# A change to a kernel

A Trainium2 kernel in Tile for eight cores. Each change is traced through the code before it is run; then its result is given, and at the end why.

## The inputs

From the reference program:

~~~python
kernel_name = 'mk_adaln_d1_jaxref_r8_02c83b'
~~~

The reference program's inputs, by name, type and shape, before any split over the cores:

~~~text
L0_attn_x: bfloat16 [2, 512, 512]
L0_attn_wq: bfloat16 [512, 4096]
L0_attn_wk: bfloat16 [512, 1024]
L0_attn_wv: bfloat16 [512, 1024]
L0_attn_wo: bfloat16 [4096, 512]
L0_ffn_w12: bfloat16 [1024, 512]
L0_ffn_b12: bfloat16 [1024]
L0_ffn_w3: bfloat16 [512, 512]
L0_ffn_b3: bfloat16 [512]
L0_c: bfloat16 [2, 512]
L0_wmod: bfloat16 [512, 3072]
~~~

## The kernel

This version passes the check below.

~~~python
from contextlib import ExitStack
import numpy as np
import ml_dtypes
import concourse.bass as bass
import concourse.tile as tile
from concourse import mybir
from concourse.libnrt import (
    CoreAddress,
    get_dma_mask_from_physical,
    logical_to_physical_core_id,
)
BF = mybir.dt.bfloat16
F32 = mybir.dt.float32
ACT = mybir.ActivationFunctionType
OP = mybir.AluOpType
AX = mybir.AxisListType
ENG = mybir.EngineType
GROUP = ("core_b", "hbm")
ORDER = """
K1@0 K0@1 rawK1 m1K1 Q2@2 m2K1 rawK0 daK1 m2K0 Q1@0 dbK1 m1K0 rawQ2 daK0 m1Q2 Q0@1 dbK0 m2Q2 rawQ1 daQ2 m1Q1 Q5@2 dbQ2
m2Q1 rawQ0 daQ1 m2Q0 Q3@0 dbQ1 m1Q0 rawQ5 daQ0 m1Q5 Q6@1 m2Q5 dbQ0 rawQ3 daQ5 m1Q3 S022@0 m2Q3 dbQ5 Q4@2 rawQ6 tt022
daQ3 m1Q6 ex022 dbQ3 S012@1 m2Q6 S032@2 tt012 rawQ4 S011@0 gb daQ6 Q7@0 tt032 ex012 dbQ6 rc022 m2Q4 ex032 S031@1 pn022
rc012 m1Q4 S030@2 V3@1 tt011 rawQ7 pn012 rc032 tt030 daQ4 ex011 V1@2 ve3 pn032 m1Q7 S020@0 S033@2 ve1 rc011 tt031 V2@0
ex030 dbQ4 m2Q7 pn011 S131@1 ex031 rc030 tt033 daQ7 ve2 rc031 tt020 dbQ7 ex033 S112@2 tt131 pn031 S132@0 ex020 V0@1
rc033 tt132 pn030 ex131 S130@1 rc020 tt112 pn033 ex132 tt130 S133@0 S013@2 pn020 T031@0 ve0 rc131 tt133 ex130 Xtr
S023@1 go pn131 rc132 tt023 S010@0 ex133 M@2 pn132 rc130 tt013 ex023 te031 pn130 S111@1 T030@1 ex013 rc133 tt010 pn133
tt111 S021@2 Mag S120@0 te030 ex010 S110@1 T131@0 ex112 rc013 rc023 rc010 T130@1 tt021 pn013 ex111 pn023 tt110 W03@0
ex021 rc112 rc111 te131 pn010 ta130 pn112 S113@2 rc021 Msg T010@0 pn111 tt113 oe03 S101@1 Mm W13@1 pn021 tt101 ex113
Mb tt120 ex110 S123@2 rc113 S121@1 te010 oe13 pn113 S102@0 T020@1 ex120 rc110 tt102 W01@0 pn110 tt123 Ma S122@0 ex101
rc120 tt121 Mtr T110@0 pn120 ex123 rc101 tt122 S001@2 S100@1 O3@1 pn101 ex121 rc123 te110 pn123 ex122 rc121 tt001
pn121 te020 ex102 ex001 rc122 rc102 tt100 S002@0 pn122 oe01 S103@2 T021@0 rc001 tt002 S000@1 W11@2 tt103 ex100 pn001
te021 pn102 ex002 T121@1 tt000 rc100 S003@0 ex103 T120@0 rc002 pn100 te121 ex000 pn002 W02@0 rc103 tt003 oe11 te120
pn103 ex003 T100@1 rc000 W12@2 oe02 pn000 rc003 te100 pn003 W10@0 oe12 T000@0 O1@2 oe10 te000 pm3 G1 snd3 G2 G3 W00@2
G4 O2@0 G0 oe00 pm1 snd1 O0a@1 pm2 snd2 O0b@0 pm0 snd0 pm0b snd0b
"""
SWAP_BY_DMA = ('K0', 'K1', 'Q0', 'Q1', 'Q2', 'Q3', 'Q4', 'Q5', 'Q6', 'Q7')
NT = 512
HD = 128
def input_shard_spec():
    return {
        "L0_attn_x": ("core_a", None, None),
        "L0_attn_wq": (None, GROUP),
        "L0_attn_wk": (None, GROUP),
        "L0_attn_wv": (None, GROUP),
        "L0_attn_wo": (GROUP, None),
        "L0_c": ("core_a", None),
        "L0_ffn_w12": (("core_a", "core_b", "hbm"), None),
        "L0_ffn_w3": (("core_a", "core_b", "hbm"), None),
    }
def _rope_tables():
    theta, factor, hi_ff, lo_ff, orig = 500000.0, 8.0, 4.0, 1.0, 1024
    inv = 1.0 / theta ** (np.arange(0, HD, 2, dtype=np.float64) / HD)
    wavelen = 2.0 * np.pi / inv
    low_wl, high_wl = orig / lo_ff, orig / hi_ff
    smooth = (orig / wavelen - lo_ff) / (hi_ff - lo_ff)
    scaled = np.where(wavelen > low_wl, inv / factor, inv)
    mid = (wavelen <= low_wl) & (wavelen >= high_wl)
    scaled = np.where(mid, (1 - smooth) * inv / factor + smooth * inv, scaled).astype(np.float32)
    freqs = np.arange(NT, dtype=np.float32)[:, None] * scaled[None, :]
    cos, sin = np.cos(freqs).T, np.sin(freqs).T
    cos_t = np.concatenate([cos, cos], axis=0)
    sin_t = np.concatenate([sin, -sin], axis=0)
    return cos_t.astype(ml_dtypes.bfloat16), sin_t.astype(ml_dtypes.bfloat16)
def kernel(tc, ins, outs):
    nc = tc.nc
    x_d = ins["L0_attn_x"]
    wq_d, wk_d, wv_d, wo_d = (ins["L0_attn_w" + n] for n in "qkvo")
    w12_d, b12_d, w3_d, b3_d = (ins["L0_ffn_" + n] for n in ("w12", "b12", "w3", "b3"))
    c_d, wmod_d = ins["L0_c"], ins["L0_wmod"]
    out_d = outs[0]
    pid = nc.sync.partition_id()
    cos_np, sin_np = _rope_tables()
    eye = np.eye(128, dtype=ml_dtypes.bfloat16)
    tri = np.where(np.tril(np.ones((128, 128), dtype=bool)), 0.0, -1e30).astype(ml_dtypes.bfloat16)
    ca_np = np.concatenate([eye, np.roll(eye, 64, axis=1)], axis=1)
    cb_np = np.concatenate([cos_np, sin_np, tri], axis=1)
    ca_d = nc.inline_tensor(ca_np, name="consts_a")
    cb_d = nc.inline_tensor(cb_np, name="consts_b")
    with ExitStack() as st:
        cp = st.enter_context(tc.sbuf_pool(name="const", bufs=1))
        wp = st.enter_context(tc.sbuf_pool(name="work", bufs=3))
        psum = st.enter_context(tc.psum_pool(name="psum", bufs=1))
        early = ExitStack()
        ep = early.enter_context(tc.sbuf_pool(name="prologue", bufs=1))
        early.enter_context(tc.manual_schedule(engines={ENG.PE, ENG.SP, ENG.DVE, ENG.Activation, ENG.Pool}))
        def bank(kind, slot, name):
            if kind == "t":
                return psum.tile([128, 1024], BF, name=name, tag=f"t{slot}")
            return psum.tile([128, 512], F32, name=name, tag=f"{kind}{slot}")
        wz = cp.tile([128, 512], BF, name="wz")
        nc.vector.memset(wz[:], 0.0)
        def warm(n, slot):
            t = bank("s", slot, "warm")
            for _ in range(n):
                nc.tensor.matmul(t[:], lhsT=wz[:, 0:128], rhs=wz[:], start=True, stop=True)
        c_sb = cp.tile([128, 4], BF, name="c_sb")
        nc.gpsimd.dma_start(out=c_sb[:], in_=c_d[0].rearrange("(p k) -> p k", k=4))
        x_sb = ep.tile([128, 4, 512], BF, name="x_sb")
        for t, q in ((0, nc.sync), (1, nc.scalar), (2, nc.sync), (3, nc.sync)):
            q.dma_start(out=x_sb[:, t, :], in_=x_d[0][t * 128 : (t + 1) * 128, :])
        consts_a = cp.tile([128, 256], BF, name="consts_a")
        nc.scalar.dma_start(out=consts_a[:], in_=ca_d[:, :])
        ident, perm = consts_a[:, 0:128], consts_a[:, 128:256]
        wmod = ep.tile([128, 4, 1024], BF, name="wmod")
        wmod_v = wmod_d.rearrange("(p k) n -> p k n", k=4)
        for j, q in ((0, nc.sync), (1, nc.scalar)):
            q.dma_start(out=wmod[:, :, j * 512 : (j + 1) * 512], in_=wmod_v[:, :, j * 512 : (j + 1) * 512])
        w12_sb = ep.tile([128, 512], BF, name="w12_sb")
        nc.sync.dma_start(out=w12_sb[:], in_=w12_d[:, :])
        w3_sb = ep.tile([64, 512], BF, name="w3_sb")
        nc.sync.dma_start(out=w3_sb[:], in_=w3_d[:, :])
        wk = cp.tile([128, 4, 256], BF, name="wk")
        nc.sync.dma_start(out=wk[:], in_=wk_d.rearrange("(k p) n -> p k n", p=128))
        cs = cp.tile([128, 1024], BF, name="cs")
        nc.sync.dma_start(out=cs[:], in_=cb_d[:, 0:1024])
        cos_t, sin_t = cs[:, 0:512], cs[:, 512:1024]
        wq = [cp.tile([128, 4, 512], BF, name=f"wq{j}") for j in range(2)]
        wq_v = wq_d.rearrange("(k p) n -> p k n", p=128)
        nc.sync.dma_start(out=wq[0][:], in_=wq_v[:, :, 0:512])
        mask = cp.tile([128, 512], BF, name="mask")
        nc.gpsimd.memset(mask[:, 0:384], 0.0)
        nc.sync.dma_start(out=mask[:, 384:512], in_=cb_d[:, 1024:1152])
        wv = cp.tile([128, 4, 256], BF, name="wv")
        nc.sync.dma_start(out=wv[:], in_=wv_d.rearrange("(k p) n -> p k n", p=128))
        nc.sync.dma_start(out=wq[1][:], in_=wq_v[:, :, 512:1024])
        blk = pid % 4
        wmb = cp.tile([128, 4, 4, 128], BF, name="wmb")
        wo = cp.tile([128, 8, 512], BF, name="wo")
        b12 = cp.tile([128, 1024], BF, name="b12")
        nc.gpsimd.memset(b12[:], 0.0)
        b3 = cp.tile([128, 512], BF, name="b3")
        xm = cp.tile([128, 512], BF, name="xm")
        def load_gate_weights():
            nc.gpsimd.memset(wmb[0:1, 0, 0, 0:1], 0.0)
            for j, sec in enumerate((2, 5, 3, 4)):
                nc.sync.dma_start(out=wmb[:, :, j, :], in_=wmod_v[:, :, bass.ds(blk * 128 + sec * 512, 128)])
        def load_output_weights():
            nc.gpsimd.memset(wo[0:1, 0, 0:1], 0.0)
            nc.sync.dma_start(out=wo[:], in_=wo_d.rearrange("(h p) n -> p h n", p=128))
            nc.sync.dma_start(out=b12[0:1, :], in_=b12_d[:].unsqueeze(0))
            nc.sync.dma_start(out=b3[:], in_=b3_d[:].unsqueeze(0).broadcast_to([128, 512]))
            nc.sync.dma_start(out=xm[:], in_=x_d[0][bass.ds(blk * 128, 128), :])
        halves = cp.tile([128, 4], F32, name="halves")
        nc.gpsimd.memset(halves[:], -0.5)
        ones = cp.tile([128, 128], BF, name="ones")
        nc.gpsimd.memset(ones[:], 1.0)
        mean = cp.tile([128, 128], BF, name="mean")
        nc.gpsimd.memset(mean[:], 1.0 / 128)
        gath = [cp.tile([128, 2, 3, 256], BF, name=f"gath{p}") for p in range(2)]
        gath4 = cp.tile([128, 512], BF, name="gath4")
        stats = cp.tile([128, 4, 6], F32, name="stats")
        mv = cp.tile([128, 4, 2], F32, name="mv")
        rstd = cp.tile([128, 4], F32, name="rstd")
        xh = ep.tile([128, 4, 512], BF, name="xh")
        th = cp.tile([128, 4], F32, name="th")
        ch = cp.tile([128, 4], F32, name="ch")
        sc = cp.tile([128, 4], BF, name="sc")
        scb = cp.tile([128, 4, 128], BF, name="scb")
        mod1 = cp.tile([128, 8], F32, name="mod1")
        def rstd_pair(t0, between):
            for t in (t0, t0 + 1):
                nc.vector.bn_aggr(mv[:, t, :], stats[:, t, :])
            between()
            nc.vector.tensor_scalar(rstd[:, t0 : t0 + 2], mv[:, t0 : t0 + 2, 1], 1e-5, None, OP.add)
            nc.gpsimd.tensor_tensor(rstd[:, t0 : t0 + 2], rstd[:, t0 : t0 + 2], halves[:, 0:2], OP.pow)
        def normalize(t):
            nc.vector.tensor_scalar(xh[:, t, :], x_sb[:, t, :], mv[:, t, 0:1], rstd[:, t : t + 1], OP.subtract, OP.mult)
        mod_ps = {}
        def mod_cols(slot, base):
            t = mod_ps[slot] = bank("mm", slot // 4, "mod_ps")
            for j in range(4):
                for k in range(4):
                    nc.tensor.matmul(
                        t[:, j : j + 1],
                        lhsT=wmod[:, k, base + j * 128 : base + (j + 1) * 128],
                        rhs=sc[:, k : k + 1],
                        start=(k == 0),
                        stop=(k == 3),
                    )
        pts = [bank("t", j, "hT_ps") for j in range(2)]
        def transpose_x(t):
            for k in range(4):
                nc.tensor.transpose(
                    pts[k // 2][:, (k % 2) * 512 + t * 128 : (k % 2) * 512 + (t + 1) * 128], xh[:, t, k * 128 : (k + 1) * 128], ident
                )
        warm(14, 0)
        nc.vector.bn_stats(stats[:, 0, :], x_sb[:, 0, :])
        nc.vector.bn_stats(stats[:, 1, :], x_sb[:, 1, :])
        nc.vector.bn_stats(stats[:, 2, :], x_sb[:, 2, :])
        nc.scalar.activation(out=th[:], in_=c_sb[:], func=ACT.Tanh, scale=0.5)
        rstd_pair(0, lambda: nc.vector.tensor_scalar(ch[:], c_sb[:], 0.5, None, OP.mult))
        nc.vector.bn_stats(stats[:, 3, :], x_sb[:, 3, :])
        rstd_pair(2, lambda: nc.vector.scalar_tensor_tensor(sc[:], th[:], 1.0, ch[:], OP.add, OP.mult))
        nc.scalar.activation(out=scb[:], in_=sc[:].unsqueeze(2).broadcast_to([128, 4, 128]), func=ACT.Copy)
        for t in range(4):
            normalize(t)
        transpose_x(0)
        mod_cols(4, 512)
        for t in (1, 2, 3):
            transpose_x(t)
        mod_cols(0, 0)
        nc.vector.tensor_scalar(mod1[:, 4:8], mod_ps[4][:, 0:4], 1.0, None, OP.add)
        nc.vector.tensor_copy(out=mod1[:, 0:4], in_=mod_ps[0][:, 0:4])
        hT = [cp.tile([128, 512], BF, name=f"hT{k}") for k in range(4)]
        for k in range(4):
            src = pts[k // 2][:, (k % 2) * 512 : (k % 2 + 1) * 512]
            if k < 2:
                nc.vector.tensor_scalar(hT[k][:], src, mod1[:, 4 + k : 5 + k], mod1[:, k : k + 1], OP.mult, OP.add)
            else:
                nc.scalar.activation(out=hT[k][:], in_=src, func=ACT.Identity, scale=mod1[:, 4 + k : 5 + k], bias=mod1[:, k : k + 1])
        mine_w = cp.tile([128, 768], BF, name="mine_w")
        wt_bank = bank("mm", 2, "wT_ps")[:].bitcast(BF)
        wt_ps = [wt_bank[:, 0:512], wt_bank[:, 512:1024]]
        for k in range(4):
            nc.tensor.transpose(wt_ps[0][:, k * 128 : (k + 1) * 128], w12_sb[:, k * 128 : (k + 1) * 128], ident)
        for k in range(4):
            nc.tensor.transpose(wt_ps[1][:, k * 64 : (k + 1) * 64], w3_sb[:, k * 128 : (k + 1) * 128], ident[0:64, 0:64])
        nc.vector.tensor_copy(out=mine_w[:, 0:512], in_=wt_ps[0])
        nc.vector.tensor_scalar(mine_w[:, 512:768], wt_ps[1][:, 0:256], 0.5, None, OP.mult)
        early.close()
        lp = st.enter_context(tc.sbuf_pool(name="late", bufs=1))
        st.enter_context(tc.manual_schedule(engines={ENG.PE, ENG.SP, ENG.DVE, ENG.Activation, ENG.Pool}))
        qT = [cp.tile([128, 512], BF, name=f"qT{h}") for h in range(8)]
        kT = [cp.tile([128, 512], BF, name=f"kT{h}") for h in range(2)]
        v_sb = [cp.tile([128, 256], BF, name=f"v{t}") for t in range(4)]
        op = {}
        live = {}
        def define(name):
            def wrap(fn):
                op[name] = fn
                return fn
            return wrap
        def head(h, dst, w, col, scale):
            @define(h)
            def _(slot):
                acc = live["acc" + h] = bank("mm", slot, "qk_ps")
                for k in (0, 2, 1, 3):
                    nc.tensor.matmul(acc[:], lhsT=w[:, k, col : col + 128], rhs=hT[k][:], start=(k == 0), stop=(k == 3))
            @define("raw" + h)
            def _():
                raw = live["raw" + h] = wp.tile([128, 512], BF, name="raw", tag="raw", bufs=4)
                nc.scalar.activation(out=raw[:], in_=live["acc" + h][:], func=ACT.Copy, scale=scale)
            def times_cos(eng):
                m1 = dst
                if h not in SWAP_BY_DMA:
                    m1 = live["m1" + h] = wp.tile([128, 512], BF, name="m1", tag="m1", bufs=4)
                eng.tensor_tensor(m1[:], live["raw" + h][:], cos_t, OP.mult)
            op["m1" + h] = lambda: times_cos(nc.vector)
            op["g1" + h] = lambda: times_cos(nc.gpsimd)
            @define("m2" + h)
            def _():
                m2 = live["m2" + h] = wp.tile([128, 512], BF, name="m2", tag="m2", bufs=5)
                nc.vector.tensor_mul(m2[:], live["raw" + h][:], sin_t)
            def swap_add(a, b):
                nc.gpsimd.dma_start(out=dst[a : a + 64, :], in_=live["m2" + h][b : b + 64, :], accum_op=OP.add)
            op["da" + h] = lambda: swap_add(0, 64)
            op["db" + h] = lambda: swap_add(64, 0)
            @define("F" + h)
            def _(slot):
                r = live["r" + h] = bank("mm", slot, "rope_ps")
                nc.tensor.matmul(r[:], lhsT=ident, rhs=live["m1" + h][:], start=True, stop=False)
                nc.tensor.matmul(r[:], lhsT=perm, rhs=live["m2" + h][:], start=False, stop=True)
            @define("re" + h)
            def _():
                nc.scalar.activation(out=dst[:], in_=live["r" + h][:], func=ACT.Copy)
        for kv in range(2):
            head(f"K{kv}", kT[kv], wk, kv * 128, HD ** -0.5)
        for h in range(8):
            head(f"Q{h}", qT[h], wq[h // 4], (h % 4) * 128, 1.0)
        def v_block(t):
            @define(f"V{t}")
            def _(slot):
                acc = live[f"V{t}"] = bank("mm", slot, "v_ps")
                for k in range(4):
                    nc.tensor.matmul(
                        acc[:, 0:256], lhsT=hT[k][:, t * 128 : (t + 1) * 128], rhs=wv[:, k, :], start=(k == 0), stop=(k == 3)
                    )
            @define(f"ve{t}")
            def _():
                nc.scalar.activation(out=v_sb[t][:], in_=live[f"V{t}"][:, 0:256], func=ACT.Copy)
        for t in range(4):
            v_block(t)
        oT = {}
        def scores(kv, i, hh):
            n = (i + 1) * 128
            key = f"{kv}{i}{hh}"
            @define("S" + key)
            def _(slot):
                s = live["s" + key] = bank("s", slot, "s_ps")
                nc.tensor.matmul(s[:, 0:n], lhsT=qT[kv * 4 + hh][:, i * 128 : n], rhs=kT[kv][:, 0:n], start=True, stop=True)
            @define("tt" + key)
            def _():
                sm = live["sm" + key] = wp.tile([128, n], F32, name="sm", tag=f"sm{i}", bufs=(8, 6, 4, 3)[i])
                nm = live["nm" + key] = wp.tile([128, 1], F32, name="nm", tag="nm", bufs=32)
                nc.vector.tensor_tensor_reduce(
                    out=sm[:],
                    in0=live["s" + key][:, 0:n],
                    in1=mask[:, 512 - n : 512],
                    scale=-1.0,
                    scalar=3e38,
                    op0=OP.add,
                    op1=OP.min,
                    accum_out=nm[:],
                )
            @define("ex" + key)
            def _():
                p = live["p" + key] = wp.tile([128, n], BF, name="p", tag=f"p{i}", bufs=(8, 5, 4, 4)[i])
                ssum = live["ssum" + key] = wp.tile([128, 1], F32, name="ssum", tag="ssum", bufs=32)
                nc.scalar.activation(
                    out=p[:], in_=live["sm" + key][:], func=ACT.Exp, bias=live["nm" + key][:], scale=-1.0, accum_out=ssum[:]
                )
            @define("rc" + key)
            def _():
                rs = live["rs" + key] = wp.tile([128, 1], F32, name="rs", tag="rs", bufs=32)
                nc.vector.reciprocal(rs[:], live["ssum" + key][:])
            @define("pn" + key)
            def _():
                q = live["pn" + key] = wp.tile([128, n], BF, name="pn", tag=f"pn{i}", bufs=8)
                nc.gpsimd.tensor_scalar(q[:], live["p" + key][:], live["rs" + key][:], 1.0, OP.mult, OP.mult)
        def turn(kv, i, g):
            key = f"{kv}{i}{g}"
            m = min(2, i + 1 - 2 * g)
            @define("T" + key)
            def _(slot):
                pt = live["pt" + key] = bank("t", slot, "pT_ps")
                for j in range(m):
                    c0 = (2 * g + j) * 128
                    for hh in range(4):
                        nc.tensor.transpose(
                            pt[:, j * 512 + hh * 128 : j * 512 + (hh + 1) * 128], live[f"pn{kv}{i}{hh}"][:, c0 : c0 + 128], ident
                        )
            def evacuate(on_act):
                pT = live["pT" + key] = wp.tile([128, m * 512], BF, name="pT", tag=f"pT{m}", bufs=4)
                if on_act:
                    nc.scalar.activation(out=pT[:], in_=live["pt" + key][:, 0 : m * 512], func=ACT.Copy)
                else:
                    nc.vector.tensor_copy(out=pT[:], in_=live["pt" + key][:, 0 : m * 512])
            op["te" + key] = lambda: evacuate(False)
            op["ta" + key] = lambda: evacuate(True)
        def weigh(kv, i):
            @define(f"W{kv}{i}")
            def _(slot):
                acc = live[f"o{kv}{i}"] = bank("mm", slot, "o_ps")
                for j in range(i + 1):
                    pT = live[f"pT{kv}{i}{j // 2}"]
                    off = (j % 2) * 512
                    nc.tensor.matmul(
                        acc[:], lhsT=v_sb[j][:, kv * 128 : (kv + 1) * 128], rhs=pT[:, off : off + 512], start=(j == 0), stop=(j == i)
                    )
            @define(f"oe{kv}{i}")
            def _():
                o = oT[kv, i] = wq[kv][:, i, :]
                nc.scalar.activation(out=o, in_=live[f"o{kv}{i}"][:], func=ACT.Copy)
        for kv in range(2):
            for i in range(4):
                for hh in range(4):
                    scores(kv, i, hh)
                for g in range((i + 2) // 2):
                    turn(kv, i, g)
                weigh(kv, i)
        recv = [cp.tile([128, 4, 256], BF, name=f"recv{h}") for h in range(2)]
        wT = cp.tile([128, 8, 768], BF, name="wT")
        gall = cp.tile([128, 8, 512], BF, name="gall")
        cc = st.enter_context(
            tc.collective(replica_groups=[list(range(8))], shared_outs=[recv[0][:], recv[1][:], *(g[:] for g in gath), gath4[:], wT[:], gall[:]], sems=9)
        )
        sem_w, sem_m, sem_r0, sem_r1, *sems_y = cc.sems
        @define("Xtr")
        def _():
            cc.remote_dma_broadcast_einops(wT[:], mine_w[:], remote_sem=sem_w, repeat="R p f -> S p R f")
            cc.wait_inc(sem_w, 16, acquire=[wT[:]])
        gm = lp.tile([128, 4, 512], BF, name="gm")
        mine_g = cp.tile([128, 512], BF, name="mine_g")
        sgn = cp.tile([128, 256], F32, name="sgn")
        mag = cp.tile([128, 256], F32, name="mag")
        @define("M")
        def _(slot):
            g_ps = live["M"] = bank("mm", slot, "g_ps")
            for k in range(4):
                nc.tensor.matmul(g_ps[:], lhsT=scb[:, k, :], rhs=wmb[:, k, :, :], start=(k == 0), stop=(k == 3))
        op["gb"] = load_gate_weights
        op["go"] = load_output_weights
        op["Msg"] = lambda: nc.vector.tensor_scalar(sgn[:], live["M"][:, 0:256], 0.0, 0.5, OP.is_ge, OP.subtract)
        op["Ma"] = lambda: nc.scalar.activation(out=mine_g[:, 256:384], in_=live["M"][:, 256:384], func=ACT.Copy)
        op["Mb"] = lambda: nc.vector.tensor_scalar(mine_g[:, 384:512], live["M"][:, 384:512], 1.0, None, OP.add)
        op["Mag"] = lambda: nc.scalar.activation(out=mag[:], in_=live["M"][:, 0:256], func=ACT.Abs, scale=2.0)
        op["Mm"] = lambda: nc.vector.scalar_tensor_tensor(mine_g[:, 0:256], mag[:], 0.5, sgn[:], OP.max, OP.mult)
        @define("Mtr")
        def _():
            cc.remote_dma_broadcast_einops(gall[:], mine_g[:], remote_sem=sem_m, repeat="R p f -> S p R f")
            cc.wait_inc(sem_m, 16, acquire=[gall[:]])
            nc.sync.dma_start(out=gm[:], in_=gall[:].rearrange("p (b r) n -> p b r n", b=2)[:, bass.ds(pid // 4, 1), :, :])
        def send(arm, to, out_ap, in_ap, sem):
            me = arm.logical % 8
            phys = logical_to_physical_core_id(arm.logical - me + to, arm.node_id_4)
            dst = CoreAddress.from_physical(phys)
            cc.remote_dma(
                out_ap,
                in_ap,
                remote_sem=sem,
                pid=dst.pnc,
                routing_id=dst.rid,
                dma_engine_mask=get_dma_mask_from_physical(arm.pa.phys, phys),
            )
        def project_out(i, name, c0, w, kind):
            part = live[f"part{i}"]
            @define("O" + name)
            def _(slot):
                acc = live["O" + name] = bank(kind, slot, "pj_ps")
                for kv in range(2):
                    for h in range(4):
                        nc.tensor.matmul(
                            acc[:, 0:w],
                            lhsT=oT[kv, i][:, h * 128 : (h + 1) * 128],
                            rhs=wo[:, kv * 4 + h, c0 : c0 + w],
                            start=(kv == 0 and h == 0),
                            stop=(kv == 1 and h == 3),
                        )
        def gate_and_send(i, name, src, c0, w):
            part = live[f"part{i}"]
            @define("pm" + name)
            def _():
                nc.vector.tensor_mul(
                    part[:, c0 : c0 + w].rearrange("p (s n) -> p s n", n=128),
                    live["O" + src][:, 0:w].rearrange("p (s n) -> p s n", n=128),
                    gm[:, c0 // 128 : (c0 + w) // 128, 0:128],
                )
            @define("snd" + name)
            def _():
                for arm in tc.SwitchCoreId([ENG.Pool], n=128):
                    me = arm.logical % 8
                    for p in range(c0 // 256, (c0 + w) // 256):
                        send(arm, (me & 4) | i, recv[p][:, me % 4, :], part[:, p * 256 : (p + 1) * 256], (sem_r0, sem_r1)[p])
        for i in range(4):
            live[f"part{i}"] = lp.tile([128, 512], BF, name=f"part{i}")
        for i in range(1, 4):
            project_out(i, str(i), 0, 512, "mm" if i > 1 else "s")
            gate_and_send(i, str(i), str(i), 0, 512)
        project_out(0, "0a", 0, 256, "s")
        project_out(0, "0b", 256, 256, "s")
        gate_and_send(0, "0", "0a", 0, 256)
        gate_and_send(0, "0b", "0b", 256, 256)
        V = nc.vector
        gb3 = lp.tile([128, 512], F32, name="gb3")
        w3g = lp.tile([128, 4, 8, 64], BF, name="w3g")
        gb = gm[:, :, 128:256]
        def fold_gate(m):
            nc.vector.tensor_tensor(
                w3g[:, m, :, :].rearrange("p (s r) n -> p s r n", s=4),
                wT[:, :, 512 + m * 64 : 512 + (m + 1) * 64].rearrange("p (s r) n -> p s r n", s=4),
                gb.rearrange("p s (r n) -> p s r n", r=2),
                OP.mult,
            )
        op["G0"] = lambda: V.tensor_tensor(gb3[:].rearrange("p (s n) -> p s n", s=4), gb, b3[:].rearrange("p (s n) -> p s n", s=4), OP.mult)
        for m in range(4):
            op[f"G{m + 1}"] = lambda m=m: fold_gate(m)
        for tok in ORDER.split():
            name, _, slots = tok.partition("@")
            op[name](*slots)
        x1 = [bank("mm", q, "rs_ps") for q in (1, 2)]
        uv = [bank("mm", 0, "f_ps")]
        filler = bank("s", 2, "filler")
        uv += [bank("s", q, "f_ps") for q in (1, 0)]
        pt = [bank("t", q, "h2_ps")[:].bitcast(F32) for q in range(2)]
        uv.append(filler)
        def bias(q):
            for m in range(2):
                r = q * 2 + m
                nc.tensor.matmul(uv[q][:, m * 128 : (m + 1) * 128], lhsT=b12[:, r * 128 : (r + 1) * 128], rhs=ones[:], start=(m == 0), stop=False)
        for p in range(2):
            nc.tensor.matmul(x1[p][:, 0:256], lhsT=ident, rhs=xm[:, p * 256 : (p + 1) * 256], start=True, stop=False)
        for p in range(2):
            cc.wait_inc((sem_r0, sem_r1)[p], 64, acquire=[recv[p][:]])
            for s in range(4):
                nc.tensor.matmul(x1[p][:, 0:256], lhsT=ident, rhs=recv[p][:, s, :], start=False, stop=(s == 3))
        for q in range(4):
            bias(q)
        for p in range(2):
            for j in range(2):
                nc.tensor.matmul(
                    pt[p][:, j * 128 : (j + 1) * 128], lhsT=gm[:, 2 * p + j, 256:384], rhs=mean[:], start=(j == 0), stop=False
                )
        for _ in range(10):
            nc.tensor.matmul(uv[3][:, 0:256], lhsT=wz[:, 0:128], rhs=wz[:, 0:256], start=False, stop=False)
        stats2 = lp.tile([128, 2, 6], F32, name="stats2")
        mv2 = cp.tile([128, 2], F32, name="mv2")
        rstd2 = cp.tile([128, 1], F32, name="rstd2")
        for p in range(2):
            nc.vector.bn_stats(stats2[:, p, :], x1[p][:, 0:256])
        nc.vector.bn_aggr(mv2[:], stats2[:])
        nc.vector.tensor_scalar(rstd2[:], mv2[:, 1:2], 1e-5, None, OP.add)
        nc.gpsimd.tensor_tensor(rstd2[:], rstd2[:], halves[:, 0:1], OP.pow)
        xc = [lp.tile([128, 256], F32, name=f"xc{p}") for p in range(2)]
        for p in range(2):
            nc.vector.scalar_tensor_tensor(
                xc[p][:].rearrange("p (s n) -> p s n", n=128),
                x1[p][:, 0:256].rearrange("p (s n) -> p s n", n=128),
                mv2[:, 0:1],
                gm[:, 2 * p : 2 * p + 2, 384:512],
                OP.subtract,
                OP.mult,
            )
        xh2 = [lp.tile([128, 256], BF, name=f"xh2_{p}") for p in range(2)]
        h2T = [lp.tile([128, 256], BF, name=f"h2T{p}") for p in range(2)]
        nc.vector.tensor_scalar(xh2[0][:], xc[0][:], rstd2[:], None, OP.mult)
        nc.vector.tensor_scalar(xh2[1][:], xc[1][:], rstd2[:], None, OP.mult)
        for p in range(2):
            for j in range(2):
                nc.tensor.matmul(
                    pt[p][:, j * 128 : (j + 1) * 128], lhsT=xh2[p][:, j * 128 : (j + 1) * 128], rhs=ident, start=False, stop=(j == 1)
                )
        nc.vector.tensor_copy(out=h2T[0][:], in_=pt[0][:, 0:256])
        nc.scalar.activation(out=h2T[1][:], in_=pt[1][:, 0:256], func=ACT.Copy)
        xb = [lp.tile([128, 256], F32, name=f"xb{p}") for p in range(2)]
        for p in range(2):
            nc.vector.tensor_add(xb[p][:], gb3[:, p * 256 : (p + 1) * 256], x1[p][:, 0:256])
        for q in range(4):
            for m in range(2):
                for k in range(4):
                    nc.tensor.matmul(
                        uv[q][:, m * 128 : (m + 1) * 128],
                        lhsT=wT[:, q * 2 + m, k * 128 : (k + 1) * 128],
                        rhs=h2T[k // 2][:, (k % 2) * 128 : (k % 2 + 1) * 128],
                        start=False,
                        stop=(m == 1 and k == 3),
                    )
        tg = [lp.tile([128, 256], F32, name=f"tg{q}") for q in range(2)]
        sg = [lp.tile([128, 256], F32, name=f"sglu{q}") for q in range(2)]
        x4 = [lp.tile([128, 256], BF, name=f"x4_{q}") for q in range(2)]
        for q in range(2):
            nc.scalar.activation(out=tg[q][:], in_=uv[q][:, 0:256], func=ACT.Tanh, scale=0.5)
            nc.vector.scalar_tensor_tensor(sg[q][:], tg[q][:], 1.0, uv[q][:, 0:256], OP.add, OP.mult)
        for q in range(2):
            nc.vector.tensor_mul(x4[q][:], sg[q][:], uv[2 + q][:, 0:256])
        y = lp.tile([128, 512], BF, name="y")
        y_ps = [bank("mm", q, "y_ps") for q in (1, 2)]
        for p in range(2):
            for m in range(4):
                nc.tensor.matmul(
                    y_ps[p][:, 0:256],
                    lhsT=x4[m // 2][:, (m % 2) * 128 : (m % 2 + 1) * 128],
                    rhs=w3g[:, m, p * 4 : (p + 1) * 4, :],
                    start=(m == 0),
                    stop=(m == 3),
                )
            nc.vector.tensor_add(y[:, p * 256 : (p + 1) * 256], y_ps[p][:, 0:256], xb[p][:])
        def half(p):
            return y[:, p * 256 : (p + 1) * 256]
        for p in range(2):
            for arm in tc.SwitchCoreId([ENG.Pool], n=128):
                me = arm.logical % 8
                if me in (1, 2, 3):
                    send(arm, 0, gath[p][:, 0, me - 1, :], half(p), sems_y[p])
                elif me > 4 and p == 1:
                    for h in range(2):
                        send(arm, 0, gath[h][:, 1, me - 5, :], half(h), sems_y[2 + h])
                elif me == 4 and p == 1:
                    send(arm, 0, gath4[:], y[:], sems_y[4])
                elif me == 0:
                    cc.wait_inc(sems_y[p], 3 * 16, acquire=[gath[p][:, 0, :, :]])
                    if p == 1:
                        for h in range(2):
                            cc.wait_inc(sems_y[2 + h], 3 * 8, acquire=[gath[h][:, 1, :, :]])
                        cc.wait_inc(sems_y[4], 8, acquire=[gath4[:]])
        out_v = out_d.rearrange("b (s p) d -> p b s d", p=128)
        def store(p, b):
            nc.sync.dma_start(out=out_v[:, b, 1:4, p * 256 : (p + 1) * 256], in_=gath[p][:, b, :, :])
        with tc.If(pid == 0):
            store(0, 0)
            store(0, 1)
            nc.sync.dma_start(out=out_v[:, 0, 0, :], in_=y[:])
            store(1, 0)
            store(1, 1)
            nc.sync.dma_start(out=out_v[:, 1, 0, :], in_=gath4[:])
~~~

## The check

Each version is built for the chip and then run in the instruction-level simulator with its race detector on. The run must end, and the outputs must be finite and agree with the reference within bounds. A version can fail by a data race, a semaphore race, a deadlock, NaN or inf, wrong values, a read of memory that it has not written, or a refusal by the build. The simulator fills memory that was never written with NaN and refuses most reads of bytes that still belong to an earlier tile. Tile gives a tile its slot at its first write; tiles of one tag take their slots in the order in which the code first writes them, while other ready work may be reordered; a deadlock over slots is found when the kernel is built.

## Change 1, to the kernel above

~~~diff
--- before.py
+++ after.py
@@ -362,9 +362,10 @@
         wT = cp.tile([128, 8, 768], BF, name="wT")
         gall = cp.tile([128, 8, 512], BF, name="gall")
         cc = st.enter_context(
-            tc.collective(replica_groups=[list(range(8))], shared_outs=[recv[0][:], recv[1][:], *(g[:] for g in gath), gath4[:], wT[:], gall[:]], sems=9)
+            tc.collective(replica_groups=[list(range(8))], shared_outs=[recv[0][:], recv[1][:], *(g[:] for g in gath), gath4[:], wT[:], gall[:]], sems=10)
         )
-        sem_w, sem_m, sem_r0, sem_r1, *sems_y = cc.sems
+        sem_w, sem_m, sem_r0, sem_r1, sem_sent, *sems_y = cc.sems
+        sent = [0] * 128
         @define("Xtr")
         def _():
             cc.remote_dma_broadcast_einops(wT[:], mine_w[:], remote_sem=sem_w, repeat="R p f -> S p R f")
@@ -394,13 +395,16 @@
             me = arm.logical % 8
             phys = logical_to_physical_core_id(arm.logical - me + to, arm.node_id_4)
             dst = CoreAddress.from_physical(phys)
+            mask = get_dma_mask_from_physical(arm.pa.phys, phys)
+            sent[arm.logical] += bin(mask).count("1")
             cc.remote_dma(
                 out_ap,
                 in_ap,
                 remote_sem=sem,
                 pid=dst.pnc,
                 routing_id=dst.rid,
-                dma_engine_mask=get_dma_mask_from_physical(arm.pa.phys, phys),
+                dma_engine_mask=mask,
+                local_sem=sem_sent,
             )
         def project_out(i, name, c0, w, kind):
             part = live[f"part{i}"]
@@ -562,6 +566,9 @@
                         for h in range(2):
                             cc.wait_inc(sems_y[2 + h], 3 * 8, acquire=[gath[h][:, 1, :, :]])
                         cc.wait_inc(sems_y[4], 8, acquire=[gath4[:]])
+                if p == 1:
+                    sources = [live[f"part{i}"][:] for i in range(4)] + [y[:]]
+                    cc.wait_inc(sem_sent, sent[arm.logical], acquire_for_writing=sources, block_collective=True)
         out_v = out_d.rearrange("b (s p) d -> p b s d", p=128)
         def store(p, b):
             nc.sync.dma_start(out=out_v[:, b, 1:4, p * 256 : (p + 1) * 256], in_=gath[p][:, b, :, :])
~~~

### Trace

1. The hunks in order.
   - `sems=9` becomes `sems=10`. The unpacking gains `sem_sent`, and `sent = [0] * 128` is a Python list filled while the kernel is being built.
   - `send` names the engine mask, adds `bin(mask).count("1")` to `sent[arm.logical]`, and passes `local_sem=sem_sent`.
   - In the last `SwitchCoreId` loop, for `p == 1`, every arm ends with `cc.wait_inc(sem_sent, sent[arm.logical], acquire_for_writing=sources, block_collective=True)`. The list `sources` holds `part0`..`part3` and `y`.
   - No tile, bank, pool tag or shape changes.

2. Semaphore unpacking. Before, 9 semaphores less four names left five in `sems_y`. Now 10 less five names again leaves five. The indices used are `sems_y[p]` (0, 1), `sems_y[2 + h]` (2, 3) and `sems_y[4]`. All exist. `sem_w`, `sem_m`, `sem_r0` and `sem_r1` keep their positions. The total of ten is small beside the 256 hardware semaphores, although the number left over by Tile's own use is not printed.

3. Index range of `sent`. Both switches use `n=128`, so `arm.logical` runs 0 to 127 and the list has 128 entries. Each arm's Python body executes once per switch, as the loop is written, so an arm adds only to its own entry. No index is out of range.

4. Is `sent` complete when it is read? `ORDER` calls `snd3`, `snd1`, `snd2`, `snd0`, `snd0b` before the tail.
   - `gate_and_send(i, str(i), str(i), 0, 512)` gives `range(0, 2)`, so two sends for each of i = 1, 2, 3: six.
   - `snd0` has c0 = 0, w = 256, giving `range(0, 1)`. `snd0b` has c0 = 256, giving `range(1, 2)`. That makes two more, eight in all per arm.
   - In the tail, p = 0 sends `half(0)` for me 1..3. At p = 1 the remaining sends precede `if p == 1:` in the same arm body.
   The number is read after the arm's last `send`, so nothing is added later.

5. What does one send add? The receiving constants give a test. `cc.wait_inc((sem_r0, sem_r1)[p], 64, ...)` collects four senders of the same group of four, so each adds 16. `3 * 16` on `sems_y[p]` collects cores 1..3, 16 each. `3 * 8` on `sems_y[2 + h]` collects cores 5..7, 8 each, and `sems_y[4]` takes 8 from core 4. The remote increment is therefore 16 inside a group and 8 across groups. That fits one increment per engine in the mask.

6. Totals by hand, with popcount 16 inside a group and 8 across.
   - Core 0: 8 × 16 = 128 and no `y` send, so it waits for 128.
   - Core 2: 128 + 16 at p = 0 + 16 at p = 1 = 160.
   - Core 4: 128 + 8 = 136.
   - Core 6: 128 + 2 × 8 = 144.
   If the local semaphore is raised once per participating engine, each total equals exactly what the core's own sends produce. The Trainium skill says that each participating engine's last descriptor posts +1, but also that an ordinary SWDGE copy has all 16 engines post. Would the local side post 16 under an 8-engine mask? Core 4 would then reach 144 against a wait for 136, and a partial set of completions could meet the wait. The remote constant of 8 shows that a masked send does not post from 16 engines on the remote side. The local side's rule is inside `cc.remote_dma` and is left out. The printed evidence favours the per-engine count.

7. Can different increments meet the wait? The DMA page warns that two DMAs in flight sharing one semaphore can make an intermediate wait pass too soon. Here eight to ten DMAs share `sem_sent`. However, its only wait asks for the whole total, and no intermediate value is waited for. With exact counts the last increment is needed, whatever the order in which sends complete. `sem_sent` is passed only as `local_sem`, so no remote core's send raises this core's copy. The warning does not bite.

8. Does the wait's amount depend on earlier arms? If `wait_inc` kept one running Python total across arms, arm 1 would wait for arm 0's 128 as well and hang. The printed tail already calls `wait_inc` inside arms, but for me == 0 only, and the first such arm is logical 0. That use therefore does not settle the point. The name and the per-arm calling style suggest a relative amount on the executing core. The implementation is left out, so some doubt remains.

9. Deadlock through Pool order? Pool on core 0 waits for `sems_y[0]`, then `sems_y[1]`, `[2]`, `[3]`, `[4]`, then `sem_sent`. Cores 1..3 issue both halves, and cores 4..7 issue their `y` sends, before their own `sem_sent` wait. No sender waits for anything that core 0 issues behind these waits. Once issued, a send completes with no action by the receiver's instruction stream. By p = 1 all earlier sends have been issued. There is no cycle.

10. Do the acquired sources exist and hold data? `live[f"part{i}"]` is set for i = 0..3 from `lp.tile(...)`, and `pm3`, `pm1`, `pm2`, `pm0`, `pm0b` write all columns: `pm0` covers 0..255 and `pm0b` 256..511. `y` is written by the two `tensor_add` calls into columns 0..255 and 256..511. All five tiles are `bufs=1` in `lp`, each with its own name, so no slot is reused. The comprehension's `i` is local to it and disturbs nothing.

11. Is `y` damaged or raced by `acquire_for_writing`? After the tail, core 0 runs `nc.sync.dma_start(out=out_v[:, 0, 0, :], in_=y[:])`. If the wait counts as a writer of `y`, Tile gives SP a dependency on Pool's switch. The wait itself stores no bytes, so `y` still holds the `tensor_add` results. The `part` tiles have no later reader. The extra edge runs forward, Pool to SP, and closes no loop.

12. Operand legality. `bin(mask)` needs an integer, and a value named a DMA mask fits that. `mask` inside `send` is a local name and shadows the SBUF tile `mask` only there. The scores' `in1=mask[:, 512 - n : 512]` resolves in the kernel's scope, not in `send`. `local_sem`, `acquire_for_writing` and `block_collective` are arguments whose definitions are left out.

13. Weighing. Payloads, destinations and remote semaphores are untouched, so wrong values or NaN have no source. The riskiest addition is the exact total on `sem_sent`. A local count that differs from the mask's popcount would give a hang or a semaphore race. The line that closes it is `sent[arm.logical] += bin(mask).count("1")`, which agrees with the 16 and 8 of the receivers' waits, together with a single wait placed after the arm's last send. The forecast is a pass, with doubt left for the unprinted collective routines.

Verdict before the run: it passes the check (chance of passing: 75 in 100).

### Result

The version passed the check.

## Why change 1 passed

A near version deadlocked:

~~~text
concourse.bass_interp.DeadlockException: Deadlock detected!
 Core 4 deadlocked waiting for Sem105 (collective_4_88), sem=136 is_ge 2560 in instruction I-7138
 Core 4 deadlocked waiting for Sem97 (barrier_Pool_Activation_PE_DVE_SP_release), sem=0 is_ge 1 in instruction I-5074
~~~

From that version to this one:

~~~diff
--- before.py
+++ after.py
@@ -366,5 +366,5 @@
         )
         sem_w, sem_m, sem_r0, sem_r1, sem_sent, *sems_y = cc.sems
-        sent = [0] * 8
+        sent = [0] * 128
         @define("Xtr")
         def _():
@@ -397,5 +397,5 @@
             dst = CoreAddress.from_physical(phys)
             mask = get_dma_mask_from_physical(arm.pa.phys, phys)
-            sent[me] += bin(mask).count("1")
+            sent[arm.logical] += bin(mask).count("1")
             cc.remote_dma(
                 out_ap,
@@ -569,5 +569,5 @@
                 if p == 1:
                     sources = [live[f"part{i}"][:] for i in range(4)] + [y[:]]
-                    cc.wait_inc(sem_sent, sent[me], acquire_for_writing=sources, block_collective=True)
+                    cc.wait_inc(sem_sent, sent[arm.logical], acquire_for_writing=sources, block_collective=True)
         out_v = out_d.rearrange("b (s p) d -> p b s d", p=128)
         def store(p, b):
~~~

`tc.SwitchCoreId([ENG.Pool], n=128)` has its Python body executed for 128 arms while the kernel is built, although a core later runs one of them. The expected count must therefore be kept per arm. `sent[arm.logical] += bin(mask).count("1")` does this: each entry gets eight `part` sends of 16 (128) plus that arm's `y` sends, giving 128 for core 0, 160 for cores 1 to 3, 136 for core 4 and 144 for cores 5 to 7.

The near version indexed with `me = arm.logical % 8`, so 16 arms shared an entry. The `me` 1 to 3 entries end at 16 × 160 = 2560, the number in the message. Core 4's semaphore stood at 136, its true total of 128 + 8, so its sends had all counted; only the requirement was wrong.

Arm 4 itself would have announced 16 × 128 + 8 = 2056. Where arms announce different totals, a wait after the join asks for the largest of them, and every announced count is waited for at the end of the kernel, so 2560 is likely such a wait; the message does not say what I-7138 is. The second line of the message, a barrier at 0, likely follows from the first.

In the passing version the largest is 160 and the join pads smaller arms up to it. The rule on arms belongs to the collective routines, which are not printed; the counts come from the code and message.

On a chip. No chip run of this version is shown, and a pass in the simulator leaves that open.

The trace in hindsight. The forecast was right. Step 3 decided it: "an arm adds only to its own entry"; step 4 placed the read after the last `send`.

Step 9 is false in "Pool on core 0 waits for `sems_y[0]`": without `block_collective` those calls execute nothing on Pool; only the `sem_sent` call is a Pool wait.

Step 7 is false in "only": the count is waited for again after the join, at the latest at the end of the kernel, for the largest total, 160, to which the join pads the smaller arms. That is still a whole total, so the step's conclusion stands.

Step 11's "The extra edge runs forward, Pool to SP" is false: `acquire_for_writing` holds later writes, and the store reads `y`.

Step 6's doubt rested on left-out lines; 136 in the near run settles 16 and 8 per send. Step 8's doubt is settled: arms may announce different totals.

To carry over. When a build-time count is gathered inside `SwitchCoreId` arms, check that its key is distinct for every arm built, and multiply out what arms sharing a key would add before the wait reads it.
